# A change to a kernel

A Trainium2 kernel in raw Bass. Each change is traced through the code before it is run; then its result is given, and at the end why.

## The inputs

From the reference program:

~~~python
kernel_name = 'mk_decoder_postln_d1_seqx_r2_0cd444'
~~~

The reference program's inputs, by name, type and shape:

~~~text
x: float32 [8, 512, 512]
ctx_1024: float32 [8, 512, 512]
L0_attn_W: float32 [512, 1536]
L0_xattn_Wq: float32 [512, 1024]
L0_xattn_bq: float32 [1024]
L0_xattn_Wk: float32 [512, 1024]
L0_xattn_bk: float32 [1024]
L0_xattn_Wv: float32 [512, 1024]
L0_xattn_bv: float32 [1024]
L0_xattn_Wo: float32 [1024, 512]
L0_xattn_bo: float32 [512]
L0_ffn_cond: float32 [4, 2048, 256]
L0_ffn_mask: float32 [4, 2048]
L0_ffn_W_shared: float32 [512, 512]
L0_ffn_W_expert: float32 [512, 512]
L0_ffn_W_gate: float32 [512, 7]
L0_ffn_bias: float32 [512]
~~~

## The kernel

This version passes the check below. Parts that the changes do not touch are left out, as marked.

~~~python
import math
from contextlib import ExitStack
import concourse.bass as bass
from concourse import mybir
F32 = mybir.dt.float32
F32R = mybir.dt.float32r
ALU = mybir.AluOpType
ACT = mybir.ActivationFunctionType
AX = mybir.AxisListType
P = 128
HI, LO = 0, 1
EPS = 1e-5
NEG = 9000000000000000.0
TERMS = ((HI, HI), (HI, LO), (LO, HI))
class Scope:
    def __init__(self, nc, ctx, stage, sems=None):
        self.nc, self.ctx, self.stage, self.sems = nc, ctx, stage, sems or ctx
    def sb(self, name, shape, dt=F32):
        step = 512 if 4 * math.prod(shape[1:]) >= 512 else 32
        return self.ctx.enter_context(self.nc.sbuf_tensor(f"{self.stage}_{name}", shape, dt, align_bytes=step))
# ... lines 21 to 26 left out
def three_pass(nc, out, stationary, moving, depth):
    last = (depth - 1, TERMS[-1])
    for k in range(depth):
        for s, m in TERMS:
            ins = nc.tensor.matmul(out, stationary(s, k), moving(m, k), start=(k == 0 and s == m == HI),
                                   stop=((k, (s, m)) == last))
    return ins
class Norm:
    def __init__(self, sc, T, D, name="norm", credit=0):
        self.T, self.D, self.credit = T, D, credit
# ... lines 37 to 39 left out
        self.summed, self.have_stat, self.step, self.have_var, self.have_std, self.normed, self.passed = (
            sc.sem(f"{name}_{n}") for n in ("summed", "have_stat", "step", "have_var", "have_std", "normed", "passed"))
    def link(self, nc, count, ins):
        count[0] = count[0] + 1
        ins.then_inc(self.step, 1)
        nc.vector.wait_ge(self.step, count[0])
    VARIANCE_STEPS, STEPS = 6, 11
# ... lines 47 to 49 left out
    def variance(self, nc, b):
        v, st, n = nc.vector, self.stat, [self.STEPS * b]
# ... lines 52 to 63 left out
    def inverse(self, nc, b):
        v, n = nc.vector, [self.STEPS * b + self.VARIANCE_STEPS]
# ... lines 66 to 71 left out
    def scale_on_pool(self, nc, b, y):
        nc.gpsimd.wait_ge(self.step, self.STEPS * b + self.STEPS)
# ... lines 74 to 87 left out
class Held:
    def __init__(self, sc, T, D, H, DK, NB):
        self.first, self.second, self.third = (sc.sb(f"{n}_buffer", [P, 2, 4, 512], F32R)
                                               for n in ("first", "second", "third"))
        self.wv_loaded, self.c_loaded = sc.sem("wv_loaded"), [sc.sem(f"c_loaded{k}") for k in range(D // P)]
        self.x_loaded = sc.sem("x1T_loaded")
# ... lines 94 to 104 left out
    x2, T = held.x2[:, u, :, :], held.norm2.T
# ... lines 106 to 108 left out
def load_ctx(nc, held, cparts, b):
    for k, loaded in enumerate(held.c_loaded):
        n = 2 * held.first.shape[-1]
        nc.sync.dma_start(as_f32(held.first[:, :, k, :]),
                          cparts[b, :, k * n:(k + 1) * n].rearrange("p (a n) -> p a n", a=2)).then_inc(loaded, 16)
def load_half(nc, dst, parts, h, loaded):
    pieces = dst.shape[2]
    for k in range(pieces):
        nc.sync.dma_start(as_f32(dst[:, :, k, :]),
                          parts[h * pieces + k].rearrange("p (a n) -> p a n", a=2)).then_inc(loaded, 16)
def self_attention(nc, sc, held, banks, x, xT, ctxT, wqT, wkT, wv, wpair, biases, ident, x1, xparts, cparts, wparts,
                   NB, S, D, QSCALE):
    T, K = S // P, D // P
    NWP = len(wparts)
    assert T == 4 and K == 4 and K == NWP and D == S
    sp, pool, act, dve, pe = nc.sync, nc.gpsimd, nc.scalar, nc.vector, nc.tensor
    proj, spsum, tpsum, opsum = banks
    A, WV, qp = held.first, held.second, held.third
# ... lines 127 to 140 left out
    wide, part = (prob, upper, gone), (pt, x1t)
# ... lines 142 to 145 left out
    (xT_loaded, x_hi, x_lo, x_loaded, q_mm, q_hi, q_lo, s_mm, v_mm, v_hi, v_lo, t_mm, pt_hi, pt_lo, av_mm, x1t_mm,
     x1t_hi, x1t_out, strip_step, cut, is_zero, masked, prob_exp, have_rden, prob_ready, y_stored, x1t_stored, base,
     ones_made, sum_mm, lower, passed) = (sc.sem(n) for n in (
         "xT_loaded", "x_hi", "x_lo", "x_loaded", "q_mm", "q_hi", "q_lo", "s_mm", "v_mm", "v_hi", "v_lo", "t_mm",
# ... lines 150 to 172 left out
    def sync_begin():
        for k in range(T):
            for w, src in enumerate((wqT, wkT)):
# ... lines 176 to 182 left out
    def sync_loads(b):
# ... lines 184 to 189 left out
        sp.dma_start(y[:, :, :], x[b].rearrange("(t p) d -> p t d", p=P)).then_inc(x_loaded, 16)
# ... lines 191 to 207 left out
    def sync_next_x1T():
        sp.wait_ge(v_mm, T * NB)
        sp.wait_ge(x1t_stored, 16 * (NB - 1))
        sp.dma_start(as_f32(held.second[:, :, :, :]), xparts[0]).then_inc(held.x_loaded, 16)
# ... lines 212 to 275 left out
    def scalar_begin():
        for k in range(T):
            for w in range(2):
                act.wait_ge(loaded[w][k], 16)
                act.copy(part[w][:, HI, k, :], wide[w][:, k, :]).then_inc(fold_hi, 1)
# ... lines 281 to 332 left out
    def vector_begin():
        for k in range(T):
            for w in range(2):
                dve.wait_ge(fold_hi, 2 * k + w + 1)
                dve.tensor_tensor(part[w][:, LO, k, :], wide[w][:, k, :], as_f32(part[w][:, HI, k, :]),
# ... lines 338 to 366 left out
    def left_part(b, j):
        i = j + 1
        if j == 0:
            dve.wait_ge(x_loaded, 16 * b + 16)
# ... lines 371 to 374 left out
    def recip(b, i):
        dve.wait_ge(prob_exp, T * b + i + 1)
        dve.reciprocal(rden[:, i:i + 1], den[:, i:i + 1]).then_inc(have_rden, 1)
# ... lines 378 to 382 left out
    def vector_batch(b):
        for i in range(T):
# ... lines 385 to 395 left out
            else:
                recip(b, i - 1)
# ... lines 398 to 401 left out
            if 0 < i < T - 1:
                recip(b, i - 1)
        recip(b, T - 1)
# ... lines 405 to 470 left out
    def tensor_begin():
        for k in range(T):
            pe.wait_ge(fold_lo, 2 * k + 2)
            for m in range(T):
                for s, r in TERMS:
                    ins = pe.matmul(fold[m], part[0][:, s, k, m * P:(m + 1) * P], part[1][:, r, k, :],
                                    start=(k == 0 and s == r == HI), stop=(k == T - 1 and (s, r) == TERMS[-1]))
                if k == T - 1:
                    ins.then_inc(a_mm, 1)
        for m in range(K):
            q_tile(0, m)
    def score_tile(b, i):
        if i >= 2:
            pe.wait_ge(cut, T * b + i - 1)
        elif i == 0:
# ... lines 486 to 500 left out
    def turn(b, k):
        if k < 2:
            wait(pe, x1t_out, K * b)
        else:
            wait(pe, norm.summed, T * b)
        pe.wait_ge(prob_ready, T * b + k + 1)
        for i in range(k + 1):
            t = pe.transpose(turned_bank(k)[:, i * P:(i + 1) * P], prob[:, i, k * P:(k + 1) * P], ident[:, :])
        t.then_inc(t_mm, 1)
    def value_sum(b, j):
        if j == 0:
            pe.wait_ge(ones_made, 1)
            pe.wait_ge(cut, T * b + T - 1)
        else:
            pe.wait_ge(lower, (T - 1) * b + j)
        pe.wait_ge(v_lo, T * b + j + 1)
        for m in (HI, LO):
            ins = pe.matmul(spsum[:, 0, :], ones[:, :], vp[:, m, j, :], start=(j == 0 and m == HI),
                            stop=(m == LO), skip_group_check=j > 0)
        ins.then_inc(sum_mm, 1)
    def av_tile(b, i):
        if i >= 2:
            pe.wait_ge(norm.summed, T * b + i - 1)
        def probabilities(h, k):
            if i == 0 and h == HI:
                pe.wait_ge(pt_lo, T * b + k + 1)
                pe.wait_ge(v_lo, T * b + k + 1)
            return pt[:, h, k, i * P:(i + 1) * P]
        if i < 2:
            pe.wait_ge(pt_lo, T * b + i + 3)
        three_pass(nc, opsum[:, i % 2, :], lambda h, k: probabilities(h, k + i), lambda h, k: vp[:, h, k + i, :],
                   T - i).then_inc(av_mm, 1)
    def tensor_batch(b):
        score_tile(b, 0)
        if b:
            x1_turn(b - 1, 2)
            x1_turn(b - 1, 3)
        for i in range(1, T):
            score_tile(b, i)
        v_tile(b, 0)
        v_tile(b, 1)
        value_sum(b, 0)
        v_tile(b, 2)
        value_sum(b, 1)
        for k in range(T):
            turn(b, k)
        v_tile(b, 3)
        value_sum(b, 2)
        for i in range(T):
            av_tile(b, i)
        if b < NB - 1:
            for m in range(K):
                q_tile(b + 1, m)
            x1_turn(b, 0)
            x1_turn(b, 1)
    me.tensor_begin, me.tensor_batch, me.x1_turn = tensor_begin, tensor_batch, x1_turn
    return me
def cross_attention(nc, sc, held, banks, before, y_steps, xparts, cparts, wqparts, wkparts, wvparts, woparts, bo, WsT,
                    ident, NB, S, D, H, DK):
    T, K = S // P, D // P
    HALVES, HH = 2, H // 2
# ... lines 562 to 571 stand in the diff
    def pieces(name):
        return 1 if name[0] == "V" else 2
    def made(g, name):
        return len(MADE) * g + len(AHEAD) + MADE.index(name) + 1
    def split(g, name, head=1):
        n = MADE.index(name)
        return (sum(map(pieces, MADE)) * g + sum(map(pieces, AHEAD)) + sum(map(pieces, MADE[:n + 1]))
                - (1 - head if name[0] != "V" else 0))
    def pair_slot(g, letter, j):
        return (g - 1, f"{letter}{j}+") if j < 2 else (g, f"{letter}{j}")
# ... lines 582 to 594 stand in the diff
    y, pt = sc.sb("y", [P, T, D]), sc.sb("pt", [P, 2, 2, S], F32R)
    osum, opart = sc.sb("osum", [P, 2, S]), sc.sb("opart", [P, S])
    sc.sb("spare", [P, S])
    vs = sc.sb("vs", [P, 2, T, HH, 2 * DK], F32R)
    wk, wq = sc.sb("wk", [P, 2, K, P], F32R), sc.sb("wq", [P, 2, K, P], F32R)
    ks = sc.sb("ks", [P, 2, 2, 2, S], F32R)
    qs = sc.sb("qs", [P, 2, 2, S], F32R)
    prob = sc.sb("prob", [P, 2, T, S])
    negmax, den, rden = held.softmax
    bks, bqs, bvs = held.bks, held.bqs, held.bvs
    projp, spsum, tpsum, opsum = banks
    (wk_loaded, wq_loaded, wo_loaded, wv_ready, wo_ready, proj_mm,
     proj_hi, proj_lo, s_mm, smax, p_exp, have_rden, p_ready, t_mm, pt_hi, pt_lo, av_mm, o_part, o_sum, op_hi,
     op_lo, wo_mm, wo_out, y_loaded, y_stored, passed) = (sc.sem(n) for n in (
         "wk_loaded", "wq_loaded", "wo_loaded", "wv_ready",
         "wo_ready", "proj_mm", "proj_hi", "proj_lo", "s_mm", "smax", "p_exp", "have_rden", "p_ready", "t_mm",
         "pt_hi", "pt_lo", "av_mm", "o_part", "o_sum", "op_hi", "op_lo", "wo_mm", "wo_out", "y_loaded", "y_stored",
# ... lines 612 to 618 stand in the diff
    me = Part()
    def load_x(b):
        sp.dma_start(as_f32(xp[:, :, :, :]), xparts[b]).then_inc(x_loaded, 16)
    def load_pair(dst, parts, pair, loaded):
        sp.dma_start(as_f32(dst[:, :, :, :]), parts[pair]).then_inc(loaded, 16)
    def load_y(g):
        sp.dma_start(y[:, :, :], y_steps[g].rearrange("(t p) d -> p t d", p=P)).then_inc(y_loaded, 16)
    def store_y(g):
        sp.wait_ge(wo_out, T * g + T)
        sp.dma_start(y_steps[g + NB].rearrange("(t p) d -> p t d", p=P), y[:, :, :]).then_inc(y_stored, 16)
        sp.wait_ge(y_stored, 16 * g + 16)
    def load_x2(u):
        sp.dma_start(held.x2[:, u, :, :], y_steps[2 * NB + u].rearrange(
            "(t p) d -> p t d", p=P)).then_inc(held.y_loaded[u], 16)
    def double_k(g, name):
        ring = int(name[1]) % 2
        for e in range(2):
            own, other = sides(e)
            sp.wait_ge(proj_lo, split(g, name, e))
            sp.dma_start(as_f32(ks[other, ring, e, :, :]),
                         as_f32(ks[own, ring, e, :, :])).then_inc(k_doubled[e], 16)
    def sync_weights():
        load_pair(wk, wkparts, 0, wk_loaded)
        load_pair(wq, wqparts, 0, wq_loaded)
    def sync_first():
        sp.wait_ge(wv_loaded, 16 * K)
        sp.sem_inc(wv_ready, 1)
        sp.wait_ge(proj_mm, made(-1, "K0+"))
        load_pair(wk, wkparts, 1, wk_loaded)
        before.store_y(NB - 1)
        double_k(-1, "K0+")
        sp.wait_ge(proj_mm, made(-1, "Q0+"))
        load_pair(wq, wqparts, 1, wq_loaded)
        before.sync_last_x1T()
        sp.wait_ge(proj_mm, made(-1, "K1+"))
        load_pair(wk, wkparts, 2, wk_loaded)
        double_k(-1, "K1+")
        sp.wait_ge(proj_mm, made(-1, "Q1+"))
        load_pair(wq, wqparts, 2, wq_loaded)
        load_y(0)
        sp.dma_start(held.bo[:, :], bo.partition_broadcast(P)).then_inc(held.bo_loaded, 16)
        before.sync_end()
    def sync_group(g, b, h, opens, closes):
        last = closes and h == HALVES - 1
        nb, nh = (0, h + 1) if closes else (b + 1, h)
        if closes:
            sp.wait_ge(proj_mm, made(g, "V3"))
            if last:
                load_x2(0)
                sp.dma_start(held.x2[:, 1, :, :],
                             WsT.rearrange("(k p) n -> p k n", p=P)).then_inc(held.ws_loaded, 16)
            else:
                load_half(nc, WV, wvparts, nh, wv_loaded)
        for name, following in (("K2", (h, 3)), ("K3", (nh, 0))):
            final = last and following[1] == 0
            sp.wait_ge(proj_mm, made(g, name))
            if not final:
                load_pair(wk, wkparts, following[0] * PAIRS + following[1], wk_loaded)
            if name == "K3" and not last:
                load_ctx(nc, held, cparts, nb)
            double_k(g, name)
            if not final:
                sp.wait_ge(proj_mm, made(g, "Q" + name[1]))
                load_pair(wq, wqparts, following[0] * PAIRS + following[1], wq_loaded)
            if name == "K3" and not last:
                load_x(nb)
        if not last:
            if closes:
                sp.wait_ge(wv_loaded, 16 * K * (nh + 1))
            sp.sem_inc(wv_ready, 1)
        if not (opens and h == 0):
            store_y(g - 1)
            load_y(g)
        if opens:
            wait(sp, wo_mm, T * g)
            load_half(nc, WO, woparts, h, wo_loaded)
        if not last:
            for name, j in (("K0+", 1), ("K1+", 2)):
                sp.wait_ge(proj_mm, made(g, name))
                load_pair(wk, wkparts, nh * PAIRS + j, wk_loaded)
                double_k(g, name)
                sp.wait_ge(proj_mm, made(g, "Q" + name[1:]))
                load_pair(wq, wqparts, nh * PAIRS + j, wq_loaded)
        if opens:
            sp.wait_ge(wo_loaded, 16 * K * (h + 1))
        sp.sem_inc(wo_ready, 1)
    def sync_all():
        sync_first()
        for h in range(HALVES):
            for b in range(NB):
                sync_group(NB * h + b, b, h, b == 0, b == NB - 1)
        sp.wait_ge(held.ws_lo, K)
        load_x2(1)
        for i in range(T):
            sp.wait_ge(wo_out, T * (GROUPS - 1) + i + 1)
            sp.dma_start(y_steps[GROUPS - 1 + NB, i * P:(i + 1) * P, :], y[:, i, :]).then_inc(y_stored, 16)
        sp.wait_ge(y_stored, 16 * (GROUPS - 1 + T))
    me.sync_weights, me.sync_all = sync_weights, sync_all
    def norm_tile(g, t):
        n, i = divmod(t, T)
        pool.wait_ge(have_rden, TILES * g + t + 1)
        pool.sem_inc(passed, 1)
        nc.gpsimd.tensor_scalar(prob[:, n % 2, i, :], prob[:, n % 2, i, :], rden[:, n % 2, i:i + 1], 1.0,
                                ALU.mult, ALU.mult).then_inc(p_ready, 1)
    def split_hi(g, j):
        pool.wait_ge(o_sum, HH * g + 2 * j + 2)
        if j == 0:
            wait(pool, wo_mm, T * g)
        pool.sem_inc(passed, 1)
        nc.gpsimd.tensor_scalar(op[:, HI, j, :], osum[:, j % 2, :], 1.0, 1.0, ALU.mult,
                                ALU.mult).then_inc(op_hi, 1)
    def split_lo(g, j):
# ... lines 731 to 753 stand in the diff
        split_lo(GROUPS - 1, PAIRS - 1)
    me.gpsimd_all = gpsimd_all
    def exp_tile(g, t):
        n, i = divmod(t, T)
        head = HH * g + n
        act.wait_ge(smax, T * head + i + 1)
        if i == 0:
            wait(act, t_mm, T * head - T)
        nc.scalar.activation(prob[:, n % 2, i, :], spsum[:, i % 2, :], ACT.Exp,
                             bias=negmax[:, n % 2, i:i + 1], scale=1.0,
                             accum_out=den[:, n % 2, i:i + 1]).then_inc(p_exp, 1)
    def proj_hi_part(g, name, u):
        bank, j = projp[:, SLOTS.index(name) % 2, :], int(name[1])
        G = g + 1 if name[-1] == "+" else g
        act.wait_ge(proj_mm, made(g, name))
        if name[0] == "V":
            if j == 0:
                wait(act, av_mm, TILES * (G - 1))
            ring = 1 - u if name[-1] == "+" else u
            nc.scalar.copy(vs[:, ring, j, :, 0:DK],
                           bank.rearrange("p (h d) -> p h d", d=DK)).then_inc(proj_hi, 1)
            return
        bias = bks if name[0] == "K" else bqs
        wait(act, s_mm, T * (HH * G + 2 * j - 2))
        for e in range(2):
            rows = sides(e)[0]
            dst = ks[rows, j % 2, e, HI, :] if name[0] == "K" else qs[rows, j % 2, e, :]
            nc.scalar.activation(dst, bank[rows, :], ACT.Identity,
                                 bias=bias[rows, bass.ds(G * PAIRS + j, 1)], scale=1.0).then_inc(proj_hi, 1)
    def pt_hi_tile(g, t):
        act.wait_ge(t_mm, TILES * g + t + 1)
        wait(act, av_mm, TILES * g + t - 1)
        nc.scalar.copy(pt[:, t % 2, HI, :], tpsum[:, t % 2, :]).then_inc(pt_hi, 1)
    def o_first(g, n):
        head = HH * g + n
        act.wait_ge(av_mm, T * head + T)
        wait(act, o_sum, head - 1)
# ... lines 791 to 808 stand in the diff
    def scalar_all():
        act.wait_ge(bias_ready, 3 * NB)
        act.wait_ge(before.lower, (T - 1) * NB)
        proj_hi_part(-1, "V0+", 1)
        before.norm.root(nc, NB - 1)
        act.wait_ge(before.w_stored, 16 * len(before.wparts) * NB)
        proj_hi_part(-1, "K0+", 1)
        proj_hi_part(-1, "Q0+", 1)
        proj_hi_part(-1, "V1+", 1)
        before.x1_hi_tile(NB - 1, 0)
        before.x1_hi_tile(NB - 1, 1)
        proj_hi_part(-1, "V2+", 1)
        before.x1_hi_tile(NB - 1, 2)
        before.x1_hi_tile(NB - 1, 3)
        act.wait_ge(before.c_stored, 16 * NB)
        exp_tile(0, 0)
        exp_tile(0, 1)
        proj_hi_part(-1, "K1+", 1)
        exp_tile(0, 2)
        exp_tile(0, 3)
        proj_hi_part(-1, "Q1+", 1)
        act.wait_ge(before.y_stored, 16 * NB)
        groups(scalar_group)
        o_first(GROUPS - 1, HH - 1)
        held.norm2.root(nc, 0)
    me.scalar_all = scalar_all
    def max_tile(g, t):
        n, i = divmod(t, T)
        dve.wait_ge(s_mm, TILES * g + t + 1)
        nc.vector.tensor_reduce(negmax[:, n % 2, i:i + 1], spsum[:, i % 2, :], AX.X, ALU.max,
                                negate=True).then_inc(smax, 1)
    def recip(g, t):
        n, i = divmod(t, T)
        dve.wait_ge(p_exp, TILES * g + t + 1)
        nc.vector.reciprocal(rden[:, n % 2, i:i + 1], den[:, n % 2, i:i + 1]).then_inc(have_rden, 1)
    def proj_lo_part(g, name, u, heads=(0, 1)):
        bank, j = projp[:, SLOTS.index(name) % 2, :], int(name[1])
        G = g + 1 if name[-1] == "+" else g
        if name[0] == "V":
            ring = 1 - u if name[-1] == "+" else u
            dve.wait_ge(proj_hi, split(g, name))
            nc.vector.tensor_tensor(vs[:, ring, j, :, DK:], bank.rearrange("p (h d) -> p h d", d=DK),
                                    as_f32(vs[:, ring, j, :, 0:DK]), ALU.subtract).then_inc(proj_lo, 1)
            return
        bias = bks if name[0] == "K" else bqs
        for e in heads:
            rows, other = sides(e)
            dve.wait_ge(proj_hi, split(g, name, e))
            if name[0] == "K":
                hi, lo = ks[rows, j % 2, e, HI, :], ks[rows, j % 2, e, LO, :]
            else:
                hi, lo = qs[rows, j % 2, e, :], qs[other, j % 2, e, :]
            nc.vector.scalar_tensor_tensor(out=lo, in0=bank[rows, :],
                                           scalar=bias[rows, bass.ds(G * PAIRS + j, 1)], in1=as_f32(hi),
                                           op0=ALU.add, op1=ALU.subtract).then_inc(proj_lo, 1)
    def add_out(g, name):
        i = int(name[1])
        if i == 0:
            dve.wait_ge(y_loaded, 16 * g)
        dve.wait_ge(wo_mm, T * (g - 1) + i + 1)
        nc.vector.tensor_tensor(y[:, i, :], projp[:, SLOTS.index(name) % 2, :], y[:, i, :],
                                ALU.add).then_inc(wo_out, 1)
    def pt_lo_tile(g, t):
        dve.wait_ge(pt_hi, TILES * g + t + 1)
        nc.vector.tensor_tensor(pt[:, t % 2, LO, :], tpsum[:, t % 2, :], as_f32(pt[:, t % 2, HI, :]),
                                ALU.subtract).then_inc(pt_lo, 1)
    def o_second(g, n):
        head = HH * g + n
        dve.wait_ge(o_part, head + 1)
        wait(dve, op_lo, PAIRS * g + n // 2 - 1)
# ... lines 879 to 908 stand in the diff
        proj_lo_part(-1, "K0+", 1)
        proj_lo_part(-1, "Q0+", 1)
        proj_lo_part(-1, "V1+", 1)
        before.x1_lo_tile(NB - 1, 0)
        before.x1_lo_tile(NB - 1, 1)
        proj_lo_part(-1, "V2+", 1)
        before.x1_lo_tile(NB - 1, 2)
        before.x1_lo_tile(NB - 1, 3)
        max_tile(0, 0)
        max_tile(0, 1)
        proj_lo_part(-1, "K1+", 1)
        max_tile(0, 2)
# ... lines 921 to 927 stand in the diff
        o_second(GROUPS - 1, HH - 1)
        x2, norm2 = held.x2[:, 0, :, :], held.norm2
        for i in range(T):
            norm2.stats(nc, 0, i, x2)
        add_out(GROUPS, "O0")
        norm2.variance(nc, 0)
        add_out(GROUPS, "O1")
        norm2.inverse(nc, 0)
        norm2.scale(nc, x2, x2)
        add_out(GROUPS, "O2")
        add_out(GROUPS, "O3")
# ... lines 939 to 945 stand in the diff
        if SLOTS[s][0] == "O":
# ... lines 947 to 969 stand in the diff
                l, r = wk[:, s, k, :], cp[:, m, k, :]
            elif name[0] == "Q":
                l, r = wq[:, s, k, :], xp[:, m, k, :]
            elif name[0] == "V":
                l, r = cp[:, s, k, j * P:(j + 1) * P], WV[:, m, k, :]
            else:
                if j == 0 and n % len(TERMS) == 0:
# ... lines 977 to 984 stand in the diff
        if i == 0:
            pe.wait_ge(proj_lo, split(*pair_slot(g, "Q", j), e))
            pe.wait_ge(k_doubled[e], 16 * (PAIRS * g + j + 1))
        wait(pe, p_exp, T * head + i - 1)
        for m in (HI, LO):
            ins = nc.tensor.matmul(spsum[:, i % 2, :], qs[:, j % 2, e, i * P:(i + 1) * P],
                                   ks[:, j % 2, e, m, :], start=(m == HI), stop=(m == LO))
        ins.then_inc(s_mm, 1)
    def turn(g, t):
        n, k = divmod(t, T)
        head = HH * g + n
        wait(pe, pt_lo, T * head + k - 1)
        for i in range(T):
            if k == 0:
                pe.wait_ge(p_ready, T * head + i + 1)
            ins = nc.tensor.transpose(tpsum[:, k % 2, i * P:(i + 1) * P],
                                      prob[:, n % 2, i, k * P:(k + 1) * P], ident[:, :])
        ins.then_inc(t_mm, 1)
    def values(g, t, u):
        n, k = divmod(t, T)
        head = HH * g + n
        if k == 0:
            wait(pe, o_sum, head - 1)
        if n == 0:
            pe.wait_ge(proj_lo, split(g, "V3") if k == T - 1 else split(g - 1, f"V{k}+"))
        pe.wait_ge(pt_lo, T * head + k + 1)
        for m in (HI, LO):
            ins = nc.tensor.matmul(opsum[:, n % 2, :], vs[:, u, k, n, :], pt[:, k % 2, m, :],
# ... lines 1013 to 1031 stand in the diff
        project(-1, "K0+", 1)
        bank_free(-1, "Q0+", False)
        project(-1, "Q0+", 1)
        bank_free(-1, "V1+", False)
        project(-1, "V1+", 1)
        before.x1_turn(NB - 1, 0)
        before.x1_turn(NB - 1, 1)
        bank_free(-1, "V2+", False)
        project(-1, "V2+", 1)
        before.x1_turn(NB - 1, 2)
        before.x1_turn(NB - 1, 3)
        pe.wait_ge(before.lower, (T - 1) * NB)
        scores(0, 0)
        scores(0, 1)
        bank_free(-1, "K1+", False)
        project(-1, "K1+", 1)
        scores(0, 2)
# ... lines 1049 to 1058 stand in the diff
                pe.wait_ge(wo_out, T * (GROUPS - 1) + i - 1)
            project(GROUPS, f"O{i}", 0)
    me.tensor_all = tensor_all
    return me
def feed_forward(nc, y_in, WeT, Wg, bias, held, ident, out, NB, S, D, NG):
    T, K, RING = S // P, D // P, 2
    SHARED, EXPERT = 0, 1
    PAD = 8
    assert NB % RING == 0 and T == 4 and K == 4 and NG < PAD
    with ExitStack() as ctx:
        sc = Scope(nc, ctx, "f")
        x2, raw = held.x2, sc.sb("raw", [P, K, D])
        W = [held.second, sc.sb("We", [P, 2, K, D], F32R)]
        graw, G = sc.sb("graw", [P, K, P]), sc.sb("G", [P, 2, K, P], F32R)
        bias_all = sc.sb("bias", [P, D])
        x2T = sc.sb("x2T", [P, RING, 2, K, S], F32R)
        z = sc.sb("z", [P, RING, T, D])
        logitT = sc.sb("logitT", [P, S])
        e = sc.sb("e", [P, T, PAD])
        gneg, den = sc.sb("gneg", [P, T]), sc.sb("den", [P, T])
        best = sc.sb("best", [P, T, PAD])
        total, route, weight = sc.sb("total", [P, T]), sc.sb("route", [P, 2, T]), sc.sb("weight", [P, T])
        prod = sc.ps("prod", [P, RING, 2, D])
        turned = sc.ps("turned", [P, 2, S])
        gateT, logit = sc.ps("gateT", [P, S]), sc.ps("logit", [P, T, P])
        (we_loaded, g_zero, g_loaded, w_hi, w_lo, b_loaded, xb_made, t_mm, x2_hi, x2_lo, gate_mm, gate_out, lt_mm,
         g_max, e_done, e_pad, w_step, w_done, prod_mm, z_mid) = (sc.sem(n) for n in (
             "we_loaded", "g_zero", "g_loaded", "w_hi", "w_lo", "b_loaded", "xb_made", "t_mm", "x2_hi", "x2_lo", "gate_mm",
             "gate_out", "lt_mm", "g_max", "e_done", "e_pad", "w_step", "w_done", "prod_mm", "z_mid"))
        ranked, passed = sc.sem("ranked"), sc.sem("passed")
        y_loaded, z_stored = held.y_loaded, [sc.sem(f"z_stored{u}") for u in range(RING)]
        WEIGHT_STEPS = 1 + T + 4
        CREDIT = 16
        norm2, norm3 = held.norm2, Norm(sc, T, D, "norm3", credit=CREDIT)
        def done(n):
            return n + CREDIT
        def batches(eng, step):
            for b in range(NB):
                step(b, b % RING, b // RING, min(RING, NB - 1 - b))
        with nc.Block() as block:
            @block.sync
            def _(sp):
                def load(u, b):
                    sp.dma_start(x2[:, u, :, :], y_in[b].rearrange("(t p) d -> p t d", p=P)).then_inc(y_loaded[u], 16)
                sp.dma_start(raw[:, :, :], WeT.rearrange("(k p) n -> p k n", p=P)).then_inc(we_loaded, 16)
                sp.wait_ge(g_zero, 1)
                sp.dma_start(graw[:, :, :NG], Wg.rearrange("(k p) n -> p k n", p=P)).then_inc(g_loaded, 16)
                sp.dma_start(bias_all[:, :], bias.partition_broadcast(P)).then_inc(b_loaded, 16)
                def step(b, u, c, more):
                    if more == RING:
                        sp.wait_ge(t_mm, K * b + K)
                        sp.wait_ge(xb_made, T * b + T)
                        load(u, b + RING)
                    if more:
# ... lines 1113 to 1118 left out
                batches(sp, step)
# ... lines 1120 to 1122 left out
            def _(pool):
# ... lines 1124 to 1135 left out
                def step(b, u, c, more):
# ... lines 1137 to 1142 left out
                batches(pool, step)
            @block.scalar
            def _(act):
# ... lines 1146 to 1158 left out
                nc.scalar.copy(G[:, HI, :, :], graw[:, :, :]).then_inc(w_hi, 1)
# ... lines 1160 to 1163 left out
                def step(b, u, c, more):
# ... lines 1165 to 1174 left out
                batches(act, step)
            @block.vector
            def _(dve):
# ... lines 1178 to 1190 left out
                def route_weights(b):
                    count = [WEIGHT_STEPS * b]
                    def link(ins):
                        count[0] = count[0] + 1
                        ins.then_inc(w_step, 1)
# ... lines 1196 to 1222 left out
                v.tensor_tensor(G[:, LO, :, :], graw[:, :, :], as_f32(G[:, HI, :, :]), ALU.subtract).then_inc(w_lo, 1)
# ... lines 1224 to 1227 left out
                def step(b, u, c, more):
# ... lines 1229 to 1249 left out
                batches(dve, step)
            @block.tensor
            def _(pe):
                pe.sem_inc(lt_mm, CREDIT)
                pe.sem_inc(prod_mm, CREDIT)
                def turn(b, u, ks):
                    pe.wait_ge(norm2.normed, T * b + T)
                    for k in ks:
                        pe.wait_ge(x2_lo, done(K * b + k - 1))
                        for i in range(T):
                            t = nc.tensor.transpose(turned[:, k % 2, i * P:(i + 1) * P], x2[:, u, i, k * P:(k + 1) * P],
                                                    ident[:, :])
                        t.then_inc(t_mm, 1)
                def gate(b, u):
                    pe.wait_ge(x2_lo, done(K * b + K))
                    pe.wait_ge(gate_out, done(b))
                    three_pass(nc, gateT[:, :], lambda s, k: G[:, s, k, :], lambda m, k: x2T[:, u, m, k, :],
# ... lines 1267 to 1279 left out
                turn(0, 0, range(K))
                pe.wait_ge(w_lo, 1)
                gate(0, 0)
                def step(b, u, c, more):
# ... lines 1284 to 1290 left out
                    if more:
                        turn(b + 1, nu, range(0, 2))
                    product(b, u, 3, SHARED)
                    if more:
                        turn(b + 1, nu, range(2, K))
# ... lines 1296 to 1298 left out
                batches(pe, step)
def decoder_layer(nc, x, xT, ctxT, wqT, wkT, wv, wpair, bq, bk, bv, bo, WsT, WeT, Wg, bias, out):
    NB, S, D = x.shape
# ... lines 1302 to 1360 left out
def kernel(x, ctx_1024, L0_attn_W, L0_xattn_Wq, L0_xattn_bq, L0_xattn_Wk, L0_xattn_bk, L0_xattn_Wv, L0_xattn_bv,
# ... lines 1362 to 1366 left out
    D, H, DK = x.shape[2], 16, 64
    K, PAIRS = D // P, H * DK // P
    def pair_columns(w):
        return w.reshape(K, P, PAIRS, P).transpose(2, 1, 0, 3).reshape(PAIRS, P, K * P)
    W, Wq, Wk, Wv, Wo = (np.asarray(a) for a in (L0_attn_W, L0_xattn_Wq, L0_xattn_Wk, L0_xattn_Wv, L0_xattn_Wo))
    halves = Wv.reshape(K, P, 2, Wv.shape[1] // 2).transpose(2, 0, 1, 3).reshape(PAIRS, P, Wv.shape[1] // 2)
    arrays = {
        "x": np.asarray(x), "xT": np.asarray(x).transpose(0, 2, 1), "ctxT": np.asarray(ctx_1024).transpose(0, 2, 1),
        "wqT": W[:, :D].T, "wkT": W[:, D:2 * D].T, "wv": W[:, 2 * D:],
        "wpair": np.stack([pair_columns(Wq), pair_columns(Wk), halves, Wo.reshape(PAIRS, P, D)], axis=1),
        "bq": np.asarray(L0_xattn_bq).reshape(PAIRS, P).T, "bk": np.asarray(L0_xattn_bk).reshape(PAIRS, P).T,
# ... lines 1378 to 1387 left out
~~~

## The check

Each version is built for the chip and then run in the instruction-level simulator with its race detector on. The run must end, and the outputs must be finite and agree with the reference within bounds. A version can fail by a data race, a semaphore race, a deadlock, NaN or inf, wrong values, a read of memory that it has not written, or a refusal by the build. The simulator fills memory that was never written with NaN and refuses most reads of bytes that still belong to an earlier tile.

## Change 1, to the kernel above

~~~diff
--- before.py
+++ after.py
@@ -562,10 +562,10 @@
     GROUPS = HALVES * NB
     PAIRS = HH // 2
     CH = HH * DK
-    TILES, AHEAD_S, AHEAD_P = T * HH, 5, 4
+    TILES, STEPS, LEAD = T * HH, T * HH // 2, 4
     assert 2 * DK == P and CH == 512 and S == 512 and PAIRS == 4 and T == 4 and GROUPS % 2 == 0
-    SLOTS = ["V3", "O0", "K2", "Q2", "O1", "O2", "K3", "Q3", "O3", "V0+", "K0+", "Q0+", "V1+", "V2+", "K1+", "Q1+"]
-    assert 2 * len(SLOTS) == TILES
+    SLOTS = ["V3", "K2", "O0", "Q2", "O1", "O2", "K3", "Q3", "O3", "V0+", "K0+", "Q0+", "V1+", "V2+", "K1+", "Q1+"]
+    assert len(SLOTS) == STEPS
     FIRST_AHEAD = SLOTS.index("V0+")
     MADE = [name for name in SLOTS if name[0] != "O"]
     AHEAD = MADE[MADE.index("V0+"):]
@@ -582,13 +582,14 @@
     def groups(body):
         for g in range(GROUPS):
             body(g, g % 2, g == 0, g == GROUPS - 1)
-    def ahead(g, t, last):
-        return [(g, t)] if t < TILES else [] if last else [(g + 1, t - TILES)]
-    def slot(t, first, last):
-        name = SLOTS[t // 2]
+    def ahead(g, step, last):
+        h, t = divmod(2 * step + LEAD, TILES)
+        return [] if h and last else [(g + h, t), (g + h, t + 1)]
+    def slot(step, first, last):
+        name = SLOTS[step]
         return None if (first and name[0] == "O") or (last and name[-1] == "+") else name
-    def head_before(g, t, first):
-        return [(g, t // T - 1)] if t else [] if first else [(g - 1, HH - 1)]
+    def head_before(g, step, first):
+        return [(g, 2 * step // T - 1)] if step else [] if first else [(g - 1, HH - 1)]
     sp, pool, act, dve, pe = nc.sync, nc.gpsimd, nc.scalar, nc.vector, nc.tensor
     WV, cp, xp = held.third, held.first, held.second
     WO, op = sc.sb("WO", [P, 2, PAIRS, D], F32R), sc.sb("op", [P, 2, PAIRS, S], F32R)
@@ -612,7 +613,7 @@
          "passed"))
     k_doubled = [sc.sem(f"k_doubled{n}") for n in range(2)]
     wv_loaded, c_loaded, x_loaded, bias_ready = held.wv_loaded, held.c_loaded, held.x_loaded, held.bias_ready
-    WS_AT = [TILES - 10 + 2 * k for k in range(K)]
+    WS_AT = [STEPS - 5 + k for k in range(K)]
     def sides(e):
         own, other = slice(0, DK), slice(DK, P)
         return (own, other) if e == 0 else (other, own)
@@ -731,23 +732,22 @@
         pool.wait_ge(op_hi, PAIRS * g + j + 1)
         nc.gpsimd.tensor_tensor(op[:, LO, j, :], osum[:, j % 2, :], as_f32(op[:, HI, j, :]),
                                 ALU.subtract).then_inc(op_lo, 1)
-    SPLIT_AT = {18: 0, 20: 1, 25: 2}
+    SPLIT_AT = {9: 0, 10: 1, 13: 2}
     def pool_group(g, u, first, last):
-        for t in range(TILES):
-            if t == 1 and not first:
+        for step in range(STEPS):
+            for tile in ahead(g, step, last):
+                norm_tile(*tile)
+            if step == 0 and not first:
                 split_hi(g - 1, PAIRS - 1)
                 split_lo(g - 1, PAIRS - 1)
-            for tile in ahead(g, t + AHEAD_P, last):
-                norm_tile(*tile)
-            if t in SPLIT_AT:
-                split_hi(g, SPLIT_AT[t])
-            if t - 1 in SPLIT_AT:
-                split_lo(g, SPLIT_AT[t - 1])
-            if last and t == TILES - AHEAD_P:
+            if step in SPLIT_AT:
+                split_hi(g, SPLIT_AT[step])
+                split_lo(g, SPLIT_AT[step])
+            if last and 2 * step + LEAD == TILES:
                 pool.wait_ge(held.bo_loaded, 16)
                 add_bo(nc, held, 0, 0)
     def gpsimd_all():
-        for t in range(AHEAD_P):
+        for t in range(LEAD):
             norm_tile(0, t)
         groups(pool_group)
         split_hi(GROUPS - 1, PAIRS - 1)
@@ -791,18 +791,19 @@
         nc.scalar.activation(opart[sides(n % 2)[0], :], opsum[0:DK, n % 2, :], ACT.Identity,
                              bias=bvs[:, bass.ds(head, 1)], scale=1.0).then_inc(o_part, 1)
     def scalar_group(g, u, first, last):
-        for t in range(TILES):
-            for tile in ahead(g, t + AHEAD_P, last):
+        for step in range(STEPS):
+            for tile in ahead(g, step, last):
                 exp_tile(*tile)
-            pt_hi_tile(g, t)
-            if t % T == 0:
-                for head in head_before(g, t, first):
+            name = slot(step, first, last)
+            if name and name[0] != "O":
+                proj_hi_part(g, name, u)
+            if step % 2 == 0:
+                for head in head_before(g, step, first):
                     o_first(*head)
-            name = slot(t, first, last)
-            if t % 2 == 1 and name and name[0] != "O":
-                proj_hi_part(g, name, u)
-            if last and t in WS_AT:
-                k = WS_AT.index(t)
+            pt_hi_tile(g, 2 * step)
+            pt_hi_tile(g, 2 * step + 1)
+            if last and step in WS_AT:
+                k = WS_AT.index(step)
                 act.wait_ge(held.ws_loaded, 16)
                 act.wait_ge(proj_mm, made(g, "Q3"))
                 nc.scalar.copy(held.second[:, HI, k, :], held.x2[:, 1, k, :]).then_inc(held.ws_hi, 1)
@@ -879,30 +880,32 @@
         rows = sides(n % 2)[0]
         nc.vector.tensor_tensor(osum[rows, n // 2 % 2, :], opsum[DK:P, n % 2, :], opart[rows, :],
                                 ALU.add).then_inc(o_sum, 1)
-    def finish_slot(g, u, t, first, last):
-        if t < 2:
-            return proj_lo_part(g - 1, SLOTS[-1], 1 - u, (t,))
-        name = slot(t - 2, first, last)
-        if name and name[0] in "KQ":
-            proj_lo_part(g, name, u, (t % 2,))
-        elif name and t % 2 == 0:
-            add_out(g, name) if name[0] == "O" else proj_lo_part(g, name, u)
+    def finish_slot(g, u, step, first, last):
+        name = slot(step, first, last)
+        if name and name[0] == "O":
+            add_out(g, name)
+        elif name:
+            proj_lo_part(g, name, u)
     def vector_group(g, u, first, last):
-        for t in range(TILES):
-            for tile in ahead(g, t + AHEAD_S, last):
+        for step in range(STEPS):
+            for tile in ahead(g, step, last):
                 max_tile(*tile)
-            finish_slot(g, u, t, first, last)
-            if t % T == 1:
-                for head in head_before(g, t - 1, first):
+            if step:
+                finish_slot(g, u, step - 1, first, last)
+            else:
+                proj_lo_part(g - 1, SLOTS[-1], 1 - u)
+            for tile in ahead(g, step, last):
+                recip(*tile)
+            if step % 2 == 0:
+                for head in head_before(g, step, first):
                     o_second(*head)
-            for tile in ahead(g, t + AHEAD_P, last):
-                recip(*tile)
-            if last and t - 1 in WS_AT:
-                k = WS_AT.index(t - 1)
+            if last and step in WS_AT:
+                k = WS_AT.index(step)
                 dve.wait_ge(held.ws_hi, k + 1)
                 nc.vector.tensor_tensor(held.second[:, LO, k, :], held.x2[:, 1, k, :],
                                         as_f32(held.second[:, HI, k, :]), ALU.subtract).then_inc(held.ws_lo, 1)
-            pt_lo_tile(g, t)
+            pt_lo_tile(g, 2 * step)
+            pt_lo_tile(g, 2 * step + 1)
     def vector_all():
         proj_lo_part(-1, "V0+", 1)
         before.vector_last_norm()
@@ -921,7 +924,6 @@
         recip(0, 0)
         max_tile(0, 3)
         recip(0, 1)
-        max_tile(0, 4)
         recip(0, 2)
         recip(0, 3)
         groups(vector_group)
@@ -939,7 +941,7 @@
     me.vector_all = vector_all
     def bank_free(g, name, first, before=True):
         s = SLOTS.index(name) - 2
-        if first and s >= 0 and SLOTS[s][0] == "O":
+        while first and s >= 0 and SLOTS[s][0] == "O":
             s -= 2
         if s < 0:
             g, s = g - 1, s + len(SLOTS)
@@ -947,23 +949,21 @@
             pe.wait_ge(wo_out, T * (g - 1) + int(SLOTS[s][1]) + 1)
         else:
             pe.wait_ge(proj_lo, split(g, SLOTS[s]))
-    def project(g, name, u, part=0, parts=1):
+    def project(g, name, u):
         G, j = (g + 1 if name[-1] == "+" else g), int(name[1])
         out = projp[:, SLOTS.index(name) % 2, :]
         mms = [(k, s, m) for k in range(K) for s, m in TERMS]
-        lo, hi = part * len(mms) // parts, (part + 1) * len(mms) // parts
-        if part == 0:
-            if name == "V0+":
-                pe.wait_ge(wv_ready, G + 1)
-            if name[0] == "K":
-                pe.wait_ge(wk_loaded, 16 * (PAIRS * G + j + 1))
-            if name[0] == "Q":
-                pe.wait_ge(wq_loaded, 16 * (PAIRS * G + j + 1))
-            if name == "Q0+":
-                pe.wait_ge(x_loaded, 16 * G + 16)
-            if name == "O0":
-                pe.wait_ge(wo_ready, g)
-        for n, (k, s, m) in enumerate(mms[lo:hi], lo):
+        if name == "V0+":
+            pe.wait_ge(wv_ready, G + 1)
+        if name[0] == "K":
+            pe.wait_ge(wk_loaded, 16 * (PAIRS * G + j + 1))
+        if name[0] == "Q":
+            pe.wait_ge(wq_loaded, 16 * (PAIRS * G + j + 1))
+        if name == "Q0+":
+            pe.wait_ge(x_loaded, 16 * G + 16)
+        if name == "O0":
+            pe.wait_ge(wo_ready, g)
+        for n, (k, s, m) in enumerate(mms):
             if name == "V0+" and n % len(TERMS) == 0:
                 pe.wait_ge(c_loaded[k], 16 * G + 16)
             if name[0] == "K":
@@ -977,8 +977,7 @@
                     pe.wait_ge(op_lo, PAIRS * (g - 1) + k + 1)
                 l, r = op[:, s, k, j * P:(j + 1) * P], WO[:, m, k, :]
             ins = nc.tensor.matmul(out, l, r, start=(n == 0), stop=(n == len(mms) - 1))
-        if part == parts - 1:
-            ins.then_inc(wo_mm if name[0] == "O" else proj_mm, 1)
+        ins.then_inc(wo_mm if name[0] == "O" else proj_mm, 1)
     def scores(g, t):
         n, i = divmod(t, T)
         head, j, e = HH * g + n, n // 2, n % 2
@@ -1013,19 +1012,20 @@
                                    start=(k == 0 and m == HI), stop=(k == T - 1 and m == LO))
         ins.then_inc(av_mm, 1)
     def tensor_group(g, u, first, last):
-        for t in range(TILES):
-            for tile in ahead(g, t + AHEAD_S, last):
+        for step in range(STEPS):
+            for tile in ahead(g, step, last):
                 scores(*tile)
-            name = slot(t, first, last)
+            name = slot(step, first, last)
             if name:
-                if t % 2 == 0:
-                    bank_free(g, name, first)
-                project(g, name, u, t % 2, 2)
-            turn(g, t)
-            if t:
-                values(g, t - 1, u)
-            elif not first:
-                values(g - 1, TILES - 1, 1 - u)
+                bank_free(g, name, first)
+                project(g, name, u)
+            for t in (2 * step - 2, 2 * step - 1):
+                if step:
+                    values(g, t, u)
+                elif not first:
+                    values(g - 1, TILES + t, 1 - u)
+            turn(g, 2 * step)
+            turn(g, 2 * step + 1)
     def tensor_all():
         pe.wait_ge(before.v_lo, T * NB)
         project(-1, "V0+", 1)
@@ -1049,10 +1049,10 @@
         scores(0, 3)
         bank_free(-1, "Q1+", False)
         project(-1, "Q1+", 1)
-        scores(0, 4)
         pe.wait_ge(before.x1t_out, K * NB)
         pe.wait_ge(before.norm.summed, T * NB)
         groups(tensor_group)
+        values(GROUPS - 1, TILES - 2, 1)
         values(GROUPS - 1, TILES - 1, 1)
         for i in range(T):
             if i >= 2:
~~~

### Trace

1. The diff, in order.
 - Constants: `TILES, STEPS, LEAD`. In `SLOTS`, K2 and O0 trade indices 1 and 2. `SLOTS.index(name) % 2` picks the `projp` bank.
 - `ahead`, `slot` and `head_before` count steps of two tiles. `WS_AT` becomes steps 11..14.
 - Pool: `SPLIT_AT` is {9:0, 10:1, 13:2}, with hi and lo in one step; touches `osum`, `op`, `prob`.
 - ACT: exp, then `proj_hi_part`, then `o_first`, then two `pt_hi_tile`.
 - DVE: two max, the whole previous slot, two recip, `o_second`, WS, two `pt_lo_tile`. `max_tile(0, 4)` is removed.
 - PE: `bank_free` loops with `while`; `project` is unsplit; two scores, the slot, two values, two turns. `scores(0, 4)` is removed, and `values(GROUPS-1, TILES-2, 1)` is added to the tail before the closing O loop.

2. Does `ahead` cover every tile once? Step 0 gives divmod(4,32), so tiles 4 and 5. Step 13 gives 30 and 31. Step 14 gives (g+1; 0,1), and step 15 gives (g+1; 2,3). In the last group, steps 14 and 15 give nothing. The prologue keeps scores and max for 0..3, so removing tile 4 leaves neither a gap nor a double. Closed by `divmod(2 * step + LEAD, TILES)`.

3. Can the scores and exp chain lock? PE step s scores tiles 2s+4 and 2s+5. `wait(pe, p_exp, T * head + i - 1)` for tile 2s+5 asks for count 2s+4, i.e. exp through 2s+3, which is ACT step s-1. Exp of tile 2s+5 needs its max, and DVE issues both max first in step s. `wait(act, t_mm, T * head - T)` at tile 4h, step 2h-2, needs 4h-4 turns, made through PE step 2h-3. All of them point back, so no cycle.

4. Turns and values. At step s, `turn(2s)` with k=0 needs `p_ready` through tile 2s+3, normed at pool step s-1. Its `pt_lo` wait of 2s-1 and the next turn's 2s are met by DVE step s-1. Values of 2s-2 and 2s-1 precede the turns and need `pt_lo` 2s, the same step. `pt_hi_tile(2s+1)` waits `av_mm` 2s, made by those values. At s=0 in a later group, `values(g - 1, TILES + t, 1 - u)` has t=-2,-1, giving tiles 30 and 31. The tail supplies 30 and 31 for the last group. Each is issued once.

5. K2 is earlier by one slot: is its ring free? `proj_hi_part` K2 waits `s_mm` ≥ 32g+8. PE step 1 issues scores 6 and 7 before K2, so 8 is reached. K3 at step 6 wants 16, reached at step 5. K0+ at step 10 wants 24 of g, reached at step 9. K1+ at step 14 wants 32, reached at step 13. First uses: K2 at tile 16 (step 6), K3 at tile 24 (step 10), K0+ at tile 0 of g+1 (step 14), Q1+ at tile 8 (step 2), after DVE step 0 finishes Q1+. `MADE` order is still V3,K2,Q2,K3,Q3,V0+..., so `made` and `split` keep their counts.

6. Heads and `op`. Head h's last value is in PE step 2h+2; `o_first` and `o_second` are in the same step of ACT and DVE. Pool j=0 at step 9 wants `o_sum` of head 1 (step 4) and `wo_mm` T*g, completed by O3 at step 8. j=1 at 10 wants head 3 (step 8); j=2 at 13 wants head 5 (step 12). `o_second` of n=4 at step 10 waits for split_lo(g,0), pool step 9; n=6 at step 14 waits for j=1, pool step 10. Pool's norm tiles come from recip, which precedes `o_second` on DVE. O0 at step 2 needs `op_lo` of j=3 from pool step 0. No cycle.

7. Sync: `sync_group` waits V3, K2, Q2, K3, Q3 in `MADE` order. Then `store_y(g-1)` waits for O3's `wo_out` at step 8, while `wv_ready` is raised before it for V0+. O0's `wo_ready` wait of g is met by the end of group g-1's sync work. Closed.

8. `projp` banks under the new list: V3 0, K2 1, O0 0, Q2 1, O1 0, O2 1, K3 0, Q3 1, O3 0, V0+ 1, K0+ 0, Q0+ 1, V1+ 0, V2+ 1, K1+ 0, Q1+ 1. `bank_free` looks at index minus 2, which is always the same bank. In a middle group O1 finds O0 and waits `wo_out` T*(g-1)+1. In the first group K3 goes 4, 2, 0 and lands on V3; the `while` serves exactly this. Inside groups each bank reuse is guarded.

9. The tail does not use `bank_free`. It runs `for i in range(T)`, `if i >= 2:`, `pe.wait_ge(wo_out, T * (GROUPS - 1) + i - 1)`, then `project(GROUPS, f"O{i}", 0)`. That wait assumes banks alternate, so that O(i) reuses the bank of O(i-2). With the old indices 1,4,5,8 the banks were 1,0,1,0. With the new indices 2,4,5,8 they are 0,0,1,0.

10. Is O0 against final O1 ordered by anything else? At i=0, PE writes 12 matmuls into bank 0 and increments `wo_mm` to T*(GROUPS-1)+1. At i=1 there is no wait in the loop. In `project`, `name == "O0"` fails, and the `op_lo` wait is under `if j == 0`, with j=1. So O1's first matmul, `start=(n == 0)`, overwrites bank 0 immediately. The reader is DVE `add_out(GROUPS, "O0")`: it waits only `wo_mm` T*(GROUPS-1)+1, comes after four `norm2.stats`, and reads `projp[:, 0, :]`. PE never waits for its `wo_out` before O1. The Trainium skill's PSUM page says two engines touching one bank and quadrant together raise a collision and that nothing arbitrates.

11. Neighbours: final O0 against bank 0's prior reader, `add_out` of O3 in the last group at DVE step 9. The tail's `values` wait for `pt_lo` from DVE step 15, later in that queue, so this is ordered. O3 waits for O1's output, and O2 in bank 1 is free. Only the O0/O1 pair is open.

12. WS copies at steps 11..14: ACT waits Q3 and `ws_loaded`, DVE waits `ws_hi` k+1 in the same step, and ACT issues it after work that depends only on earlier or equal steps. No lock.

13. Weighing: the group pipeline traces through without a cycle or unwritten read. The closing O loop leaves PE's write of O1 and DVE's read of O0 in one PSUM bank with nothing between them, on every schedule. The values would probably be wrong too, but the unordered access is expected to be reported first.

Verdict before the run: it fails with a data race (chance of passing: 3 in 100).

### Result

The version failed with a data race.

~~~text
PsumBankConflict: PSUM bank conflict (core 0): DVE READ(a_proj) and the earlier PE WRITE(a_proj) both use PSUM bank 0, partitions 0-31, and nothing orders them: the earlier instruction is PE instruction #8831 and engine DVE is only synchronized with PE instructions through #8828.
Prior Instruction I-25365 :  PE Matmult out=[dt.float32@a_proj_set:[[1024, 128], [1, 512]]] in=[dt.float32r@c_WO_set:[[4096, 128], [1, 512]], dt.float32r@c_op_set+2176:[[4096, 128], [1, 128]]] start_tensor_calc=False stop_tensor_calc=False tile_size=(128, 128) tile_position=(0, 0) 
Current Instruction I-12868 : DVE TensorTensor wait:S[c_wo_mm]>=61 out=[dt.float32@c_y_set:[[2048, 128], [1, 512]]] in=[dt.float32@a_proj_set:[[1024, 128], [1, 512]], dt.float32@c_y_set:[[2048, 128], [1, 512]]] op=AluOpType.add  update:S[c_wo_out]++1
~~~

## Trying a fix

Steps 9 and 10 found this fault. The DVE read is `add_out(GROUPS, "O0")`, waiting for `c_wo_mm` 61, which PE #8828 supplies as O0's last matmul. PE #8831 is an O1 matmul already writing the same bank 0, with no wait for `wo_out`.

~~~diff
--- before.py
+++ after.py
@@ -1056,6 +1056,6 @@
         values(GROUPS - 1, TILES - 1, 1)
         for i in range(T):
-            if i >= 2:
-                pe.wait_ge(wo_out, T * (GROUPS - 1) + i - 1)
+            if i:
+                pe.wait_ge(wo_out, T * (GROUPS - 1) + max(i - 1, 1))
             project(GROUPS, f"O{i}", 0)
     me.tensor_all = tensor_all
~~~

O1 now waits for `wo_out` T*(GROUPS-1)+1, the increment of O0's `add_out`; O2 and O3 keep counts of 1 and 2 past the base, and O3 needs O1's. `add_out` of O0 needs only O0's matmuls and earlier work, so no cycle arises. The new `SLOTS` order stays, and `bank_free` covers reuse inside groups. What remains is a second fault hidden in the tail or the feed-forward part, which seems unlikely. Chance of passing: 91 in 100.

The patched version passed the check.

The pass confirms that final O1's wait for the first tail `add_out` removes the conflict and leaves no deadlock; the patched version was not run on a chip. The patch cures the fault. O2's wait adds nothing after O1's. Final O1's matmuls no longer overlap the add of final O0; choosing alternating banks for the tail in both `project` and `add_out` would keep that overlap. The new `SLOTS` order and the step pipeline stay.

## Why change 1 failed

The rule is the one in the Trainium skill's PSUM page: two engines on one bank and quadrant at once collide, with no arbitration. Before the change, final O0 and final O1 sat in different banks, so O1 needed no wait. A chip would be harmed as well: O1 may overwrite the sum before DVE reads it, or collide with the read.

The trace in hindsight. The verdict was right. Steps 9 and 10 decided it: recomputing the banks from the new indices, then finding no wait before the final O1.

Step 7 is false in "waits for O3's `wo_out` at step 8": PE projects O3 at step 8, but `finish_slot(g, u, step - 1, ...)` raises `wo_out` at DVE step 9, as step 11 has it. Its wait for V3 holds only under `if closes`, and its wait for Q3 only under `if not final`, so the last group has none. In step 4, the `pt_lo` count of 2s that the values need comes from DVE step s-1; "the same step" is right only if it means that one. Step 10 is false in "it waits only `wo_mm`": for i=0 `add_out` also waits `y_loaded` at `16 * g`, a load that does not order PE's O1 against the read. None of these alters the verdict.

The patched version keeps the reordered `SLOTS` and the step pipeline, so its pass supports, in the simulator, the trace's finding that the group pipeline neither locks nor races. The wrong values named in step 13 were not tested separately.

To carry over. When a change reorders a list whose index picks a PSUM bank, recompute the banks at every user of that index, including a tail that relies on fixed alternation instead of the general bank-free wait.
